# A change to a kernel

A Trainium2 kernel in raw Bass. Each change is traced through the code before it is run; then its result is given, and at the end why.

## The inputs

From the reference program:

~~~python
kernel_name = 'mk_gnn_preln_d1_gnn_r32_bf7e59'
~~~

The reference program's inputs, by name, type and shape:

~~~text
x: float32 [3125, 128]
src: int32 [103125]
dst: int32 [103125]
L0_gnn_Wq: float32 [2, 128, 128]
L0_gnn_bq: float32 [2, 128]
L0_gnn_Wk: float32 [2, 128, 128]
L0_gnn_bk: float32 [2, 128]
L0_gnn_Wv: float32 [2, 128, 128]
L0_gnn_bv: float32 [2, 128]
L0_gnn_Wo: float32 [2, 128, 128]
L0_gnn_bo: float32 [2, 128]
L0_gnn_Wpos: float32 [2, 128, 128]
L0_gnn_bpos: float32 [2, 128]
L0_gnn_Wdeg: float32 [2, 1, 128]
L0_gnn_bdeg: float32 [2, 128]
L0_gnn_ln1_g: float32 [2, 128]
L0_gnn_ln1_b: float32 [2, 128]
L0_gnn_ln2_g: float32 [2, 128]
L0_gnn_ln2_b: float32 [2, 128]
L0_gnn_W1: float32 [2, 128, 512]
L0_gnn_b1: float32 [2, 512]
L0_gnn_W2: float32 [2, 512, 128]
L0_gnn_b2: float32 [2, 128]
~~~

## The kernel

This version passes the check below. Parts that the changes do not touch are left out, as marked.

~~~python
from contextlib import ExitStack
import numpy as np
import concourse.bass as bass
from concourse import mybir
F32 = mybir.dt.float32
BF16 = mybir.dt.bfloat16
I32 = mybir.dt.int32
U32 = mybir.dt.uint32
U8 = mybir.dt.uint8
ALU = mybir.AluOpType
ACT = mybir.ActivationFunctionType
AX = mybir.AxisListType.X
ENG = mybir.EngineType
P = 128
# ... lines 15 to 17 left out
BLOCKS = -(-N // P)
# ... lines 19 to 21 left out
G = 4
RING = 8
OH = 8
OHT = 4
SEAMS = BLOCKS - 1
SEAM_GROUPS = SEAMS // G
MAIN_GROUPS = -(-(TILES - SEAMS) // G)
GROUPS = SEAM_GROUPS + MAIN_GROUPS
MAIN = MAIN_GROUPS * G
TILES_P = SEAMS + MAIN
HOTS = 2 * SEAM_GROUPS + MAIN_GROUPS
ROW_END, ROW_BEGIN, ROW_MAIN = 0, 32, 32 + SEAMS
SC = -(-(ROW_MAIN + MAIN) // P)
TC = -(-TILES_P // P)
BODY = 4
BODIES = HOTS // BODY
FC = FF // P
# ... lines 39 to 45 stand in the diff
HI = NP // LO
PAIR = 2
RANKED = BLOCKS - 1
CHUNK_SIZES = (3, 3, 3, 3, 3, 3, 3, 2, 2)
CHUNKS = [(sum(CHUNK_SIZES[:c]), size) for c, size in enumerate(CHUNK_SIZES)]
NCH = len(CHUNKS)
CB = max(CHUNK_SIZES)
def ready(c):
    last = CHUNKS[c][0] + CHUNKS[c][1]
    return GROUPS if last == BLOCKS else SEAM_GROUPS - (-(last * (MAIN - 2) // RANKED) // G)
READY = [ready(c) for c in range(NCH)]
# ... lines 57 to 72 left out
KV_PAIRS = [(b, min(2, BLOCKS - b)) for b in range(0, BLOCKS, 2)]
KV_EARLY = 4
# ... lines 75 to 79 left out
ROW_TILE = G - 1
# ... lines 81 to 88 left out
LATE = NCH - 2
# ... lines 90 to 94 left out
def parts_at(s, late):
    for c in range(NCH) if s < GROUPS else reversed(range(NCH)):
# ... lines 97 to 99 left out
            at = moved[0] if moved else -1 if at in late else at
        yield c, at
def step_of(n):
# ... lines 103 to 112 stand in the diff
def is_seam(n):
    return n % GROUPS < SEAM_GROUPS
def row_of(n, at_begin=False):
    g = n % GROUPS
    if g < SEAM_GROUPS:
        return (ROW_BEGIN if at_begin else ROW_END) + g * G
    return ROW_MAIN + (g - SEAM_GROUPS) * G
def hots(n):
    l, g = step_of(n)
    return range(l * HOTS + 2 * g, l * HOTS + 2 * g + 2) if g < SEAM_GROUPS else range(l * HOTS + SEAM_GROUPS + g, l * HOTS + SEAM_GROUPS + g + 1)
def group_of(m):
    l, h = divmod(m, HOTS)
    return l * GROUPS + (h // 2 if h < 2 * SEAM_GROUPS else h - SEAM_GROUPS)
def sums(n):
    return G + 1 if is_seam(n) else gathers(n)
def sums_by(n):
    return sum(sums(k) for k in range(n))
# ... lines 130 to 186 left out
def build(nc, x_in, src_flat, src_tiles, dst_tiles, dst_last, weights, out):
    with ExitStack() as ctx:
        def sb(name, shape, dt=F32):
            return ctx.enter_context(nc.sbuf_tensor(name, shape, dt))
        def sem(name):
# ... lines 192 to 197 stand in the diff
        ones3 = sb("ones3", [PARTS, P], BF16)
        ident = sb("ident", [P, P])
        eps = sb("eps", [P, 1])
        minus_p = sb("minus_p", [P, 1])
        plus_p = sb("plus_p", [P, 1])
        zeros = sb("zeros", [P, G * H])
# ... lines 204 to 211 left out
        kv_bias = sb("kv_bias", [P, KV])
# ... lines 213 to 221 left out
        loop_kv = sb("loop_kv", [P, 2, CB, KV])
# ... lines 223 to 233 left out
        srcidx = sb("srcidx", [P, SC * P], U32)
        rankrow = sb("rankrow", [1, SC * P], I32)
        relT = sb("relT", [P, 2, BODY, G * P], BF16)
# ... lines 237 to 242 stand in the diff
        prod = sb("prod", [P, G, D])
        att = sb("att", [P, 2, G * H])
        attc = sb("attc", [P, 2, G * H])
        attnan = sb("attnan", [P, 2, G * H], U8)
        msg = sb("msg", [P, 2, G, AGG])
# ... lines 248 to 260 left out
        after = sb("after", [BLOCKS, 1])
# ... lines 262 to 300 left out
        step_dst_f, step_src_f = (spare[:, k * SC * P:(k + 1) * SC * P] for k in range(2))
# ... lines 302 to 341 left out
        s_rows_f = sem("s_rows_f")
# ... lines 343 to 371 left out
        s_first_table = sem("s_first_table")
# ... lines 373 to 395 left out
        s_table = [sem(f"s_table{u}") for u in range(2)]
# ... lines 397 to 400 left out
        s_rel_bf = sem("s_rel_bf")
        s_rel_table = sem("s_rel_table")
        s_relT = [sem(f"s_relT{u}") for u in range(2)]
# ... lines 404 to 409 stand in the diff
        s_qe = sem("s_qe")
        s_prod = sem("s_prod")
        s_att = sem("s_att")
# ... lines 413 to 416 left out
        s_msg = sem("s_msg")
        s_agg_ps = sem("s_agg_ps")
        s_agg = sem("s_agg")
# ... lines 420 to 422 left out
        def bank_blocks(phase, c, what):
            return bank[TURN[phase, c, what][0]][:, 0:CHUNKS[c][1] * D].rearrange("p (b c) -> p b c", c=D)
# ... lines 425 to 432 left out
        def buffer(phase, c):
            return (phase * NCH + c) % 2
        def stored(phase, c):
            return 16 * sum(CHUNKS[k][1] for p in range(1, phase + 1) for k in range(NCH)
                            if buffer(p, k) == buffer(phase, c) and (p, k) <= (phase, c))
        def kv_of(b0, nb):
            at = [(first_b, t) for first_b, end_b, t in kv_nat if first_b <= b0 and b0 + nb <= end_b]
            first_b, t = at[0]
            return t[:, (b0 - first_b) * KV:(b0 - first_b + nb) * KV].rearrange("p (b c) -> p b c", c=KV)
        def moved(c):
            return 16 * sum(NAT[k][1] for k in range(c % 2, c + 1, 2))
        def turn_no(phase, c):
            return (phase - 1) * NCH + c + 1
        def last_p(c):
            return "pq" if c == NCH - 1 else f"p{CHUNKS[c][1] - 1}"
        def sum_ps(n, j):
            each = -(-sums(n) // 2)
# ... lines 450 to 455 stand in the diff
        perm_ps = bank[0][:, 3 * BLOCKS:4 * BLOCKS]
        deg_ps = bank[0][:, 2 * P:2 * P + BLOCKS]
        degsum_ps = bank[0][:, 3 * P:3 * P + 1]
        def by_block(t, n, size_of=BLOCKS):
            return t.unsqueeze(1).broadcast_to([P, n, size_of])
# ... lines 461 to 463 left out
        def read_ranks(engine, n):
            if is_seam(n):
                return read_block_ranks(engine, n % GROUPS * G, sums(n))
            return nc.values_load_multi_w_load_instructions(rankrow[0:1, row_of(n):row_of(n) + G], engines=(engine,), min_val=0, max_val=BLOCKS - 1,
                                                            skip_runtime_bounds_check_because="a count of the blocks whose steps have ended")[1]
        def read_perm(engine, b0, nb, top=BLOCKS - 1):
# ... lines 470 to 473 left out
        def _(sp):
# ... lines 475 to 492 left out
            def rel_rows(body):
# ... lines 494 to 496 left out
                to = relT[:, body % 2, :, :].rearrange("p r c -> p (r c)")
                if is_seam(group):
                    ends = row_of(group) - ROW_END
                    rows_of = rel_table[ROW_END:ROW_END + 2 * (ROW_BEGIN - ROW_END), :].rearrange("(a h s) e -> a h s e", a=1, h=2)
                    sp.dma_start(to.rearrange("p (h c) -> p h c", h=2),
                                 rows_of[:, :, ends:ends + 2 * G, :].rearrange("a h s e -> a h (s e)").broadcast_to([P, 2, 2 * G * P])).then_inc(s_relT[body % 2], 16)
                else:
# ... lines 504 to 509 stand in the diff
                sp.dma_start(row_src[0:1, i, :], step_src[row:row + 1, c * P:(c + 1) * P]).then_inc(s_row_src, 16)
            table = kv_table[0].rearrange("(b p) c -> p b c", p=P)
            for i in KV_ORDER:
                b0, nb = KV_PAIRS[i]
# ... lines 514 to 517 left out
                sp.dma_start(table[:, b0:b0 + nb, :], kv_of(b0, nb)).then_inc(s_first_table, 16)
            sp.wait_ge(s_row_src, 16 * len(ROW_GROUPS))
            for c, (b0, nb) in enumerate(NAT):
                ranks = read_block_ranks(ENG.SP, b0, nb)
                sp.wait_ge(*read(0, c, "q"))
                for j, r in enumerate(ranks):
# ... lines 524 to 528 left out
            def load_loops(c):
                b0, nb = CHUNKS[c]
                blocks = read_perm(ENG.SP, b0, nb)
                if c == 0:
                    sp.wait_ge(s_first_table, 16 * len(KV_PAIRS))
# ... lines 534 to 538 left out
            def load_x0():
                sp.wait_ge(s_x_ranked, 16 * BLOCKS)
                for b0, nb in NAT:
                    for j, r in enumerate(read_block_ranks(ENG.SP, b0, nb)):
                        sp.dma_start(x0[:, bass.ds(r, 1), :], by_block[:, b0 + j:b0 + j + 1, :]).then_inc(s_x0, 16)
            def store_table(l, c):
                b0, nb = CHUNKS[c]
                blocks = read_perm(ENG.SP, b0, nb)
                table = kv_table[l].rearrange("(b p) c -> p b c", p=P)
                for j, b in enumerate(blocks):
                    sp.wait_ge(*read(l, c, f"p{j}"))
                    sp.dma_start(table[:, bass.ds(b, 1), :], qkv[:, buffer(l, c), j:j + 1, D:3 * D]).then_inc(s_table[buffer(l, c)], 16)
            def store_out(c):
                b0, nb = CHUNKS[c]
                ranks = read_perm(ENG.SP, b0, min(nb, RANKED - b0), RANKED - 1)
                sp.wait_ge(*read(L, c, "y"))
                by_block = out[0:RANKED * P, :].rearrange("(b p) c -> p b c", p=P)
                for j, b in enumerate(ranks):
# ... lines 557 to 572 stand in the diff
                nodes = nc.values_load_multi_w_load_instructions(row_src[0:1, i, p0:p1], engines=(ENG.SP,), min_val=0, max_val=NP - 1,
                                                                 skip_runtime_bounds_check_because="the number of a node")[1]
                for p, node in zip(range(p0, p1), nodes):
                    sp.dma_start(kv_rows[p:p + 1, k % 2, :], kv_table[l][bass.ds(node, 1), :]).then_inc(s_kv_rows[k % 2], 16)
            for l in range(L):
                for s in range(SLOTS):
# ... lines 579 to 584 stand in the diff
                            fetch_rows(l, i, part)
                    if (l, s) == (0, 2 * BODY):
                        load_x0()
                    for c, at in parts_at(s, LATE_SP):
# ... lines 589 to 596 left out
        def _(pool):
            def iota(t, pattern, base, per_partition=0):
                pool.iota(t, pattern, base=base, channel_multiplier=per_partition, allow_small_or_imprecise_dtypes=True).then_inc(s_const, 1)
            iota(thr[:], [[P, BLOCKS - 1]], P)
            pool.memset(ones[:], 1.0).then_inc(s_const, 1)
            iota(digit, [[1, LO], [0, 2]], 0)
            iota(pinned[:, 0:RANKED], [[1, RANKED]], 0)
# ... lines 604 to 607 left out
            iota(plus_p[:], [[0, 1]], 0, 1)
            iota(backward[:], [[-1, BLOCKS]], BLOCKS - 1)
            iota(blockno, [[0, P]], 0, 1)
            pool.wait_ge(s_const, STEP_CONSTS - 1)
            pool.affine_select(out=ident[:], in_=ident[:], compare_op=ALU.not_equal, fill=1.0, base=0, pattern=[[-1, P]], channel_multiplier=1).then_inc(s_const, 1)
            iota(stepno[:], [[P, SC]], 0, 1)
            iota(main_no[:], [[P, SC]], 0, 1)
# ... lines 615 to 620 stand in the diff
            pool.affine_select(out=main_no[:, 0:1], in_=main_no[:, 0:1], compare_op=ALU.is_ge, fill=0.0, base=-ROW_MAIN, pattern=[[0, 1]], channel_multiplier=1).then_inc(s_const, 1)
            pool.affine_select(out=valid[:], in_=valid[:], compare_op=ALU.is_ge, fill=0.0, base=N - 1, pattern=[[-P, BLOCKS]], channel_multiplier=-1).then_inc(s_const, 1)
            for k, rows_of in enumerate((slice(0, LO), slice(LO, 2 * LO))):
                pool.wait_ge(s_const, CONSTS - 2 + k)
                pool.tensor_copy(halves[rows_of, LO:2 * LO], ident[rows_of, rows_of]).then_inc(s_const, 1)
            pool.wait_ge(s_const, CONSTS)
# ... lines 627 to 629 left out
            def split_bias():
                pool.wait_ge(*read(0, 0, "bias"))
# ... lines 632 to 638 left out
            for l in range(L):
                pool.wait_ge(s_w[l], 16)
                pool.tensor_copy(wdeg_wide[:, l, :], w[l][:, V_WDEG:V_WDEG + 1].broadcast_to([P, D])).then_inc(s_wdeg, 1)
# ... lines 642 to 646 left out
            pool.tensor_copy(step_dst_f, step_dst).then_inc(s_rows_f, 1)
            pool.tensor_copy(step_src_f, step_src).then_inc(s_rows_f, 1)
            pool.wait_ge(s_rows_f, 1)
            pool.wait_ge(s_block128, 1)
            by_step = step_dst_f.rearrange("p (c e) -> p c e", e=P)
            pool.tensor_tensor(by_step, by_step, block128[:].unsqueeze(2).broadcast_to([P, SC, P]), ALU.subtract).then_inc(s_rows_f, 1)
            pool.wait_ge(s_rows_f, 3)
# ... lines 654 to 659 left out
            for n in range(L * GROUPS):
                l, g = step_of(n)
                if n == 0:
                    pool.wait_ge(s_first_table, 16 * len(KV_PAIRS))
                elif g == 0:
                    for u in range(2):
                        c = NCH - 1 - u
                        pool.wait_ge(s_table[buffer(l, c)], stored(l, c))
                if n >= RING:
                    pool.wait_ge(s_msg, n - RING + 1)
                for j in range(pool_gathers(n)):
                    step = row_of(n, at_begin=True) + j
                    pool.indirect_dma_start(kvr[:, n % RING, j, :], None, kv_table[l], bass.IndirectOffsetOnAxis(ap=srcidx[:, step:step + 1], axis=0)).then_inc(s_kv[n % RING], 16)
        @program.tensor
        def _(pe):
# ... lines 675 to 684 left out
            pe.matmul(bank[0][:, 0:BLOCKS - 1], ones[:], count[:], start=True, stop=True).then_inc(s_first_ps, 1)
            def hist_step(k):
                pe.wait_ge(s_hist_oh, k + 1)
                buf = k % 2
                for t in range(HP):
                    two, e = t // 2 * PAIR, t % 2
                    mm = pe.matmul(counts_ps, oh_low[:, buf, two:two + PAIR, :, e].rearrange("p i n -> p (i n)"), oh_high[:, buf, two:two + PAIR, :, e].rearrange("p i n -> p (i n)"),
                                   start=k == 0 and t == 0, stop=k == HSTEPS - 1 and t == HP - 1)
                mm.then_inc(s_hist_mm, 1)
            def fold_bias():
                pe.wait_ge(s_const, CONSTS)
                claim(0, 0, "posT")
                for l in range(L):
                    pe.wait_ge(s_w[l], 16)
                    mm = pe.transpose(use(0, 0, "posT")[:, l * D:(l + 1) * D], w[l][:, W_POS:W_POS + D], ident[:])
                mm.then_inc(full(0, 0, "posT")[0], 1)
                pe.wait_ge(s_pos_bias, L)
                pe.wait_ge(s_wq, L)
                for l in range(L):
                    for r in range(3):
                        mm = pe.matmul(use(0, 0, "bias")[:, 3 * l + r:3 * l + r + 1], w[l][:, W_QKV + r * D:W_QKV + (r + 1) * D], pos_bias[:, l:l + 1], start=True, stop=True)
                mm.then_inc(full(0, 0, "bias")[0], 1)
# ... lines 707 to 722 left out
            def turn_rows(k):
                which, half = divmod(k, 2)
                rows_f = (step_dst_f, step_src_f)[which]
                pe.wait_ge(s_rows_f, (3, 2)[which])
                claim(0, k, "rows")
                for c in range(half * 4, min(SC, (half + 1) * 4)):
                    mm = pe.transpose(use(0, k, "rows")[:, c % 4 * P:(c % 4 + 1) * P], rows_f[:, c * P:(c + 1) * P], ident[:])
                mm.then_inc(full(0, k, "rows")[0], 1)
            def turn_nat(c):
# ... lines 732 to 734 left out
                for j in range(nb):
                    mm = pe.transpose(use(0, c, "T")[:, j * P:(j + 1) * P], xn_nat[:, b0 + j, :], ident[:])
                mm.then_inc(full(0, c, "T")[0], 1)
            def keys_values(i):
# ... lines 739 to 743 left out
                for j in range(nb):
                    o = use(0, i, "kv")[:, j * KV:(j + 1) * KV]
                    mm = pe.matmul(o, xnT_nat[:, (b0 + j) * P:(b0 + j + 1) * P], w[0][:, W_QKV + D:W_QKV + 3 * D], start=True, stop=i < KV_EARLY)
                    if i >= KV_EARLY:
                        mm = bias_row(o, 0, R_QKV + 1, 2)
# ... lines 749 to 753 left out
            def queries(c):
                b0, nb = NAT[c]
                claim(0, c, "q")
                for j in range(nb):
                    o = use(0, c, "q")[:, j * D:(j + 1) * D]
                    pe.matmul(o, xnT_nat[:, (b0 + j) * P:(b0 + j + 1) * P], w[0][:, W_QKV:W_QKV + D], start=True, stop=False)
                    mm = bias_row(o, 0, R_QKV)
# ... lines 761 to 797 left out
            for h in range(2):
                mm = pe.matmul(deg_ps, halves[:, (1 - h) * LO:(3 - h) * LO], counts[:, h::2], start=h == 0, stop=h == 1)
# ... lines 800 to 816 left out
            def turn(phase, c, which):
                if which == "out":
                    pe.wait_ge(s_norm, (phase - 1) * NCH + c + 1)
# ... lines 820 to 824 left out
                for j in range(CHUNKS[c][1]):
                    mm = pe.transpose(bank_cols(phase, c, which)[:, j * P:(j + 1) * P], xn[:, buffer(phase, c), j, :], ident[:])
                mm.then_inc(full(phase, c, which)[0], 1)
            def project(phase, c, j):
# ... lines 829 to 832 left out
                pe.matmul(o, xnT[:, buffer(phase, c), j * P:(j + 1) * P], w[phase][:, W_QKV:W_QKV + 3 * D], start=False, stop=True).then_inc(full(phase, c, f"p{j}")[0], 1)
            def project_last(phase, c):
                for j in range(CHUNKS[c][1]):
# ... lines 836 to 839 left out
                    pe.matmul(o, xnT[:, buffer(phase, c), j * P:(j + 1) * P], w[phase][:, W_QKV + D:W_QKV + 3 * D], start=False, stop=True).then_inc(full(phase, c, f"p{j}")[0], 1)
                claim(phase, c, "pq")
                for j in range(CHUNKS[c][1]):
                    o = use(phase, c, "pq")[:, j * D:(j + 1) * D]
                    bias_row(o, phase, R_QKV, 1, begins=True)
                    mm = pe.matmul(o, xnT[:, buffer(phase, c), j * P:(j + 1) * P], w[phase][:, W_QKV:W_QKV + D], start=False, stop=True)
                mm.then_inc(full(phase, c, "pq")[0], 1)
            def attention_out(phase, c):
                l = phase - 1
                claim(phase, c, "o")
                for j in range(CHUNKS[c][1]):
# ... lines 851 to 853 left out
                    mm = pe.matmul(o, xnT[:, buffer(phase, c), j * P:(j + 1) * P], w[l][:, W_O:W_O + D], start=False, stop=True)
                mm.then_inc(full(phase, c, "o")[0], 1)
            def hidden(phase, c, f):
# ... lines 857 to 859 left out
                pe.matmul(bank_cols(phase, c, f"f{f}"), w[l][:, W_1 + f * P:W_1 + (f + 1) * P], xnT[:, buffer(phase, c), 0:CHUNKS[c][1] * P], start=True, stop=True).then_inc(full(phase, c, f"f{f}")[0], 1)
            def ff_out(phase, c, blocks, done):
# ... lines 862 to 864 left out
                for j in blocks:
                    o = bank_blocks(phase, c, "y")[:, j, :]
                    bias_row(o, l, R_2, begins=True)
                    for f in range(FC):
                        if j == 0:
                            pe.wait_ge(*read(phase, c, f"f{f}"))
                        mm = pe.matmul(o, hT[:, f, j * P:(j + 1) * P], w[l][:, W_2 + f * D:W_2 + (f + 1) * D], start=False, stop=f == FC - 1)
                if done:
                    mm.then_inc(full(phase, c, "y")[0], 1)
# ... lines 874 to 902 left out
            def edge_q(n):
# ... lines 904 to 907 left out
                for j in range(gathers(n)):
                    for h, m in enumerate(hots(n)):
                        mm = pe.matmul(bank[2][:, j * D:(j + 1) * D], onehotT[:, m % OHT, j, :],
                                       q[:, bass.ds(ranks[j + h], 1), :].rearrange("p a c -> p (a c)"), start=h == 0, stop=h == len(hots(n)) - 1)
                mm.then_inc(s_qe, 1)
            def edge_sum(n):
                pe.wait_ge(s_msg, n + 1)
                pe.wait_ge(s_den, n + 1)
                pe.wait_ge(s_oh, hots(n)[-1] + 1)
                for k in range(sums(n)):
                    of = [(m, k - h) for h, m in enumerate(hots(n)) if 0 <= k - h < G]
# ... lines 919 to 924 stand in the diff
                if l:
                    pe.wait_ge(s_q, l * NCH)
                else:
                    for u in range(2):
                        pe.wait_ge(s_q_ranked[u], moved(NATS - 1 - (NATS - 1 - u) % 2))
                edge_q(l * GROUPS)
                for s in range(SLOTS):
                    n = l * GROUPS + s
                    if s + 1 < GROUPS:
# ... lines 934 to 939 stand in the diff
            def root_var(s_var, var, source, target, s_done):
                act.wait_ge(s_var, var)
                act.activation(target, source, ACT.Sqrt, bias=eps[:]).then_inc(s_done, 1)
            act.wait_ge(s_digits_i, 1)
            act.copy(low, low_i).then_inc(s_digits, 1)
            act.wait_ge(s_digits_i, 2)
            act.copy(high, high_i).then_inc(s_digits, 1)
            act.wait_ge(s_const, CONSTS)
            for b in range(BLOCKS):
# ... lines 949 to 952 left out
                act.activation(xn_nat[:, b, :], x_raw[:, b, :], ACT.Square, bias=x_raw[:, b, 0:1], scale=-1.0, accum_out=x_sums[:, 1, b:b + 1]).then_inc(s_squares_in, 1)
# ... lines 954 to 956 left out
            def rectify(b0, b1):
                for b in range(b0, b1):
                    act.activation(x_nat[:, b, :], x_raw[:, b, :], ACT.Relu, bias=shift[:, b:b + 1], scale=rstd[:, b:b + 1], accum_out=x_sums[:, 0, b:b + 1]).then_inc(s_relu, 1)
# ... lines 960 to 967 left out
            def first_layer_norm(h):
# ... lines 969 to 971 left out
                for b in range(b0, b1):
                    act.activation(xn_nat[:, b, :], x_nat[:, b, :], ACT.Identity, bias=shift[:, b:b + 1], scale=rstd[:, b:b + 1]).then_inc(s_xn_nat, 1)
            def untranspose_nat(c):
                cols = slice(NAT[c][0] * P, (NAT[c][0] + NAT[c][1]) * P)
                act.wait_ge(*full(0, c, "T"))
                act.activation(xnT_nat[:, cols], bank[TURN[0, c, "T"][0]][:, 0:cols.stop - cols.start], ACT.Identity,
                               bias=w[0][:, V_B1:V_B1 + 1], scale=w[0][:, V_G1:V_G1 + 1]).then_inc(read(0, c, "T")[0], 1)
            def keep_rows(k):
                act.wait_ge(*full(0, k, "rows"))
                cols = slice(k % 2 * 4 * P, min(SC, (k % 2 + 1) * 4) * P)
                act.copy((rel, srcidx)[k // 2][:, cols], bank[TURN[0, k, "rows"][0]][:, 0:cols.stop - cols.start]).then_inc(read(0, k, "rows")[0], 1)
            def keep_degree(l):
                act.wait_ge(*full(0, l, "u"))
                act.copy(u_deg[:, l, :], bank[TURN[0, l, "u"][0]][:, 0:3 * D]).then_inc(read(0, l, "u")[0], 1)
# ... lines 986 to 990 left out
            act.copy(wposT, bank[TURN[0, 0, "posT"][0]][:, 0:L * D].rearrange("p (l c) -> p l c", l=L)).then_inc(read(0, 0, "posT")[0], 1)
# ... lines 992 to 1005 left out
            act.copy(bias_parts[:], bank[TURN[0, 0, "biasT"][0]][0:PARTS * L * RC, 0:D]).then_inc(read(0, 0, "biasT")[0], 1)
# ... lines 1007 to 1009 left out
            act.copy(kv_bias[:], bank[TURN[0, 0, "wide"][0]][:, 0:KV]).then_inc(read(0, 0, "wide")[0], 1)
# ... lines 1011 to 1013 left out
            act.activation(degstd[:], degsum_ps, ACT.Sqrt, scale=1.0 / (N - 1)).then_inc(s_degstd, 1)
            def loop1_exp(c):
                b0, nb = CHUNKS[c]
                act.wait_ge(s_loop1_att, c + 1)
                act.activation(loops[:, b0:b0 + nb, D:AGG], loop_att[:, b0 * H:(b0 + nb) * H].rearrange("p (b h) -> p b h", h=H), ACT.Exp).then_inc(s_loop1_ex, 1)
            def untranspose(phase, c, which):
# ... lines 1020 to 1022 left out
                if which == "out":
                    act.copy(target, bank_cols(phase, c, which)).then_inc(s_done, 1)
                elif which == "ln2":
                    wl = w[phase - 1]
                    act.activation(target, bank_cols(phase, c, which), ACT.Identity, bias=wl[:, V_B2:V_B2 + 1], scale=wl[:, V_G2:V_G2 + 1]).then_inc(s_done, 1)
                else:
                    wl = w[phase]
                    act.activation(target, bank_cols(phase, c, which), ACT.Identity, bias=wl[:, V_B1:V_B1 + 1], scale=wl[:, V_G1:V_G1 + 1]).then_inc(s_done, 1)
            def keep_queries(phase, c):
                act.wait_ge(*read(phase, c, last_p(c)))
                act.copy(blocks_of(q, c), qkv[:, buffer(phase, c), 0:CHUNKS[c][1], 0:D]).then_inc(s_q, 1)
            def loop_exp(phase, c):
                b0, nb = CHUNKS[c]
                act.wait_ge(s_loop_att, turn_no(phase, c))
                act.activation(agg[:, b0:b0 + nb, D:AGG], loop_att[:, b0 * H:(b0 + nb) * H].rearrange("p (b h) -> p b h", h=H), ACT.Exp).then_inc(s_loop_ex, 1)
            def gelu(phase, c, f):
# ... lines 1039 to 1042 left out
                elif f == 0 and phase > 1:
                    act.wait_ge(*full(phase - 1, NCH - 1, "y"))
                act.activation(hT[:, f, 0:nb * P], bank_cols(phase, c, f"f{f}"), ACT.Gelu, bias=w[l][:, V_FF + f:V_FF + f + 1]).then_inc(read(phase, c, f"f{f}")[0], 1)
# ... lines 1046 to 1073 left out
            def edge_spread(n):
                for h, m in enumerate(hots(n)):
                    r = 2 * h + n % GROUPS % 2 if is_seam(n) else m % BODY
                    if m % BODY == 0:
                        act.wait_ge(s_relT[m // BODY % 2], 16 * (m // BODY // 2 + 1))
                    if m:
                        act.wait_ge(s_ohT, m)
                    act.activation(apart[:], relT[:, m // BODY % 2, r, :], ACT.Abs, bias=minus_p[:]).then_inc(s_apart, 1)
                    act.wait_ge(s_apart, m + 1)
# ... lines 1083 to 1088 stand in the diff
                act.activation(ex[:, 0:t * H], attc[:, n % 2, 0:t * H], ACT.Exp).then_inc(s_ex, 1)
# ... lines 1090 to 1095 stand in the diff
                keep_degree(l)
            for l in range(L):
                for s in range(SLOTS):
                    n = l * GROUPS + s
                    if s < GROUPS:
# ... lines 1101 to 1106 stand in the diff
        @program.vector
        def _(dve):
            links = [0]
            def link(instruction):
# ... lines 1111 to 1113 left out
            def hist_digit(k, oh, values, count_of):
                shape = [P, HP, count_of, 2]
                of_step = values[:, k * HT:(k + 1) * HT].rearrange("p (q e) -> p q e", e=2)
                return dve.tensor_tensor(oh[:, k % 2, :, :, :], digit[:, 0:count_of, :].unsqueeze(1).broadcast_to(shape), of_step.unsqueeze(2).broadcast_to(shape), ALU.is_equal)
# ... lines 1118 to 1156 left out
            def place_steps():
# ... lines 1158 to 1160 left out
                dve.tensor_copy(blockrank[:], bank[0][0:1, BLOCKS:2 * BLOCKS]).then_inc(s_blockrank, 1)
# ... lines 1162 to 1164 left out
                dve.wait_ge(s_const, CONSTS)
# ... lines 1166 to 1194 left out
            def position_bias():
                dve.wait_ge(*full(0, 0, "bias"))
                added = bank[TURN[0, 0, "bias"][0]][:, 0:L * 3].rearrange("p (l c) -> p l c", l=L)
                dve.tensor_tensor(bias_col[:, :, R_QKV:R_QKV + 3], bias_col[:, :, R_QKV:R_QKV + 3], added, ALU.add).then_inc(read(0, 0, "bias")[0], 1)
            def fold_positions(l):
                dve.wait_ge(*full(0, l, "fold"))
                dve.tensor_tensor(w[l][:, W_QKV:W_QKV + 3 * D], w[l][:, W_QKV:W_QKV + 3 * D], bank[TURN[0, l, "fold"][0]][:, 0:3 * D], ALU.add).then_inc(read(0, l, "fold")[0], 1)
# ... lines 1202 to 1242 left out
            def add_degrees(i):
                b0, nb = KV_PAIRS[i]
                k = TURN[0, i, "kv"][0]
                to = kv_of(b0, nb)
# ... lines 1247 to 1294 left out
            def attention_norm(phase, c):
# ... lines 1296 to 1302 left out
                dve.reciprocal(rsum[:, b0:b0 + nb, :], agg[:, b0:b0 + nb, D:AGG]).then_inc(s_rsum, 1)
                dve.wait_ge(s_rsum, m)
                dve.tensor_tensor(by_head(xn[:, buffer(phase, c), 0:nb, :]), by_head(blocks_of(agg[:, :, 0:D], c)),
                                  rsum[:, b0:b0 + nb, :].unsqueeze(3).broadcast_to([P, nb, H, HD]), ALU.mult).then_inc(s_norm, 1)
# ... lines 1307 to 1313 left out
            def qkv_out(phase, c, j):
                k = TURN[phase, c, f"p{j}"][0]
                dve.wait_ge(*full(phase, c, f"p{j}"))
                if j == 0:
# ... lines 1318 to 1320 left out
                    if c >= 2:
                        dve.wait_ge(s_table[buffer(phase, c)], stored(phase, c - 2))
                r = CHUNKS[c][0] + j
                dve.scalar_tensor_tensor(out=qkv[:, buffer(phase, c), j, :], in0=u_deg[:, phase, :], scalar=deg[:, 1, r:r + 1], in1=bank[k][:, 0:3 * D], op0=ALU.mult, op1=ALU.add).then_inc(s_read[k], 1)
            def qkv_out_last(phase, c):
# ... lines 1326 to 1328 left out
                dve.wait_ge(s_table[buffer(phase, c)], stored(phase, c - 2))
                for j in range(nb):
                    k = TURN[phase, c, f"p{j}"][0]
                    dve.wait_ge(*full(phase, c, f"p{j}"))
                    dve.scalar_tensor_tensor(out=qkv[:, buffer(phase, c), j, D:3 * D], in0=u_deg[:, phase, D:3 * D], scalar=deg[:, 1, b0 + j:b0 + j + 1], in1=bank[k][:, 0:KV], op0=ALU.mult, op1=ALU.add).then_inc(s_read[k], 1)
# ... lines 1334 to 1353 left out
            def loop_values(phase, c):
                b0, nb = CHUNKS[c]
                dve.wait_ge(s_loop_ex, turn_no(phase, c))
                dve.tensor_tensor(by_head(agg[:, b0:b0 + nb, 0:D]), by_head(qkv[:, buffer(phase, c), 0:nb, 2 * D:3 * D]),
                                  agg[:, b0:b0 + nb, D:AGG].unsqueeze(3).broadcast_to([P, nb, H, HD]), ALU.mult).then_inc(s_agg0, 1)
# ... lines 1359 to 1362 left out
            def loop1_values(c):
                b0, nb = CHUNKS[c]
                dve.wait_ge(s_loop1_ex, c + 1)
                dve.tensor_tensor(by_head(loops[:, b0:b0 + nb, 0:D]), by_head(loop_kv[:, c % 2, 0:nb, D:KV]),
                                  loops[:, b0:b0 + nb, D:AGG].unsqueeze(3).broadcast_to([P, nb, H, HD]), ALU.mult).then_inc(s_loop1, 1)
# ... lines 1368 to 1402 left out
            def edge_onehot(n):
                for h, m in enumerate(hots(n)):
                    row = row_of(n, at_begin=h == 1)
                    if m >= OH:
                        dve.wait_ge(s_agg_ps, group_of(m - OH) + 1)
                    dve.tensor_tensor(onehot[:, m % OH, :, :], iota_ps.unsqueeze(1).broadcast_to([P, G, P]),
                                      rel[:, row:row + G].unsqueeze(2).broadcast_to([P, G, P]), ALU.is_equal).then_inc(s_oh, 1)
# ... lines 1410 to 1416 stand in the diff
                    dve.tensor_tensor(prod[:, t, :], kv_rows[:, k % 2, 0:D], bank[2][:, t * D:(t + 1) * D], ALU.mult)
                dve.tensor_tensor(prod[:, 0:t, :], kvr[:, n % RING, 0:t, 0:D], bank[2][:, 0:t * D].rearrange("p (j c) -> p j c", c=D), ALU.mult).then_inc(s_prod, 1)
            def edge_att(n):
                dve.wait_ge(s_prod, n + 1)
                t = gathers(n)
                dve.tensor_reduce(att[:, n % 2, 0:t * H], prod[:, 0:t, :].rearrange("p j (h d) -> p (j h) d", d=HD), AX, ALU.add).then_inc(s_att, 1)
            def edge_clip(n):
                dve.wait_ge(s_att, n + 1)
                cols = slice(0, gathers(n) * H)
                dve.tensor_tensor(attnan[:, n % 2, cols], att[:, n % 2, cols], att[:, n % 2, cols], ALU.not_equal)
                dve.tensor_scalar(attc[:, n % 2, cols], att[:, n % 2, cols], -50.0, 50.0, ALU.max, ALU.min).then_inc(s_clip, 1)
            def edge_guard(n):
                dve.wait_ge(s_clip, n + 1)
                cols = slice(0, gathers(n) * H)
# ... lines 1431 to 1437 stand in the diff
                dve.tensor_tensor(by_head(msg[:, n % 2, 0:t, 0:D]), by_head(kvr[:, n % RING, 0:t, D:KV]),
                                  ex[:, 0:t * H].rearrange("p (j h) -> p j h", h=H).unsqueeze(3).broadcast_to([P, t, H, HD]), ALU.mult).then_inc(s_msg, 1)
            def edge_add(n, j, ranks):
                if j == 0:
                    dve.wait_ge(s_agg_ps, n + 1)
                dve.wait_ge(s_agg, sums_by(n) + j)
                target = agg[:, bass.ds(ranks[j], 1), :].rearrange("p a c -> p (a c)")
                dve.tensor_tensor(target, target, sum_ps(n, j), ALU.add).then_inc(s_agg, 1)
            def edge_iteration(n):
                g = n % GROUPS
                ranks = read_ranks(ENG.DVE, n - 2) if g >= 2 else None
                def add(j):
# ... lines 1450 to 1476 left out
            for c in range(NATS):
# ... lines 1478 to 1481 left out
                elif c == 3:
                    dve.wait_ge(s_degR_ps, 1)
                    dve.tensor_copy(deg[:, 1, :], degR_ps).then_inc(s_degR, 1)
                    dve.wait_ge(s_first_table, 16 * len(KV_PAIRS))
# ... lines 1486 to 1496 left out
            for l in range(L):
                if l:
                    dve.wait_ge(s_agg0, l * NCH)
# ... lines 1500 to 1546 left out
~~~

## The check

Each version is built for the chip and then run in the instruction-level simulator with its race detector on. The run must end, and the outputs must be finite and agree with the reference within bounds. A version can fail by a data race, a semaphore race, a deadlock, NaN or inf, wrong values, a read of memory that it has not written, or a refusal by the build. The simulator fills memory that was never written with NaN and refuses most reads of bytes that still belong to an earlier tile.

## Change 1, to the kernel above

~~~diff
--- before.py
+++ after.py
@@ -39,7 +39,7 @@
 COUNT_CONSTS = 2
 HIST_CONSTS = 3
 STEP_CONSTS = 12
-CONSTS = 26
+CONSTS = 27
 KV = 2 * D
 AGG = D + H
 LO = 64
@@ -103,10 +103,26 @@
     return n // GROUPS, n % GROUPS
 def gathers(n):
     return min(G, TILES - n % GROUPS * G)
+PICK_GROUPS = [28 + 25 * i for i in range(7)]
+PICK_AHEAD = BLOCKS + 3
+def by_pick(n):
+    return n % GROUPS in PICK_GROUPS
+def pick_turn(n):
+    l, g = step_of(n)
+    return l * len(PICK_GROUPS) + PICK_GROUPS.index(g)
+def pick_at(n):
+    l, g = step_of(n)
+    for i, to in enumerate(PICK_GROUPS):
+        if 0 <= g - (to - PICK_AHEAD) < BLOCKS:
+            return l * len(PICK_GROUPS) + i, g - (to - PICK_AHEAD)
+    return None, None
+def pick_group(k):
+    l, i = divmod(k, len(PICK_GROUPS))
+    return l * GROUPS + PICK_GROUPS[i]
 def by_rows(n):
     return n % GROUPS in ROW_GROUPS
 def pool_gathers(n):
-    return gathers(n) - by_rows(n)
+    return gathers(n) - by_rows(n) - by_pick(n)
 def row_turn(n):
     l, g = step_of(n)
     return l * len(ROW_GROUPS) + ROW_GROUPS.index(g)
@@ -192,6 +208,7 @@
             return ctx.enter_context(nc.semaphore(name))
         bank = [ctx.enter_context(nc.psum_tensor(f"bank{i}", [P, 512], F32)) for i in range(8)]
         kv_table = [nc.dram_tensor(f"kv_table{l}", [NP, KV], F32, kind="Internal").ap() for l in range(L)]
+        pick_table = nc.dram_tensor("pick_table", [len(PICK_GROUPS), P], F32, kind="Internal").ap()
         rel_table = nc.dram_tensor("rel_table", [SC * P, P], BF16, kind="Internal").ap()
         iota_free = sb("iota_free", [P, P])
         ones = sb("ones", [P, P])
@@ -237,6 +254,11 @@
         apart = sb("apart", [P, G * P], BF16)
         kvr = sb("kvr", [P, RING, G, KV])
         kv_rows = sb("kv_rows", [P, 2, KV])
+        pick_src = sb("pick_src", [P, 2, P])
+        pick_kv = sb("pick_kv", [P, 2, KV])
+        pick_apart = sb("pick_apart", [P, P], BF16)
+        pick_hot = sb("pick_hot", [P, 2, P])
+        minus_node = sb("minus_node", [P, BLOCKS])
         row_src = sb("row_src", [1, len(ROW_GROUPS), P], I32)
         onehot = sb("onehot", [P, OH, G, P])
         onehotT = sb("onehotT", [P, OHT, G, P])
@@ -404,6 +426,13 @@
         s_apart = sem("s_apart")
         s_kv = [sem(f"s_kv{r}") for r in range(RING)]
         s_row_src = sem("s_row_src")
+        s_pick_table = sem("s_pick_table")
+        s_pick_src = [sem(f"s_pick_src{u}") for u in range(2)]
+        s_pick_kv = [sem(f"s_pick_kv{u}") for u in range(2)]
+        s_pick_apart = sem("s_pick_apart")
+        s_pick_hot = sem("s_pick_hot")
+        s_picked = sem("s_picked")
+        s_pick_kept = sem("s_pick_kept")
         s_kv_rows = [sem(f"s_kv_rows{u}") for u in range(2)]
         s_oh = sem("s_oh")
         s_ohT = sem("s_ohT")
@@ -450,6 +479,7 @@
             return bank[4 + 2 * (n % 2) + j // each][:, j % each * AGG:(j % each + 1) * AGG]
         ex = bank[0][:, G * H:2 * G * H]
         iota_ps = bank[0][:, P:2 * P]
+        picked = bank[0][:, 2 * P:4 * P]
         counts_ps = bank[2][:, 0:2 * HI]
         degT_ps = bank[2][0:BLOCKS, P:2 * P]
         degR_ps = bank[2][:, 2 * P:2 * P + BLOCKS]
@@ -504,6 +534,10 @@
                     sp.dma_start(to, rel_table[row_of(group):row_of(group) + BODY * G, :].rearrange("(a s) e -> a (s e)", a=1).broadcast_to([P, BODY * G * P])).then_inc(s_relT[body % 2], 16)
             rel_rows(0)
             rel_rows(1)
+            sp.wait_ge(s_rows_f, 2)
+            for i, g in enumerate(PICK_GROUPS):
+                c, row = divmod(row_of(g, at_begin=True) + ROW_TILE, P)
+                sp.dma_start(pick_table[i:i + 1, :], step_src_f[row:row + 1, c * P:(c + 1) * P]).then_inc(s_pick_table, 16)
             sp.wait_ge(s_rows, 16 * 2 * SC)
             for i, g in enumerate(ROW_GROUPS):
                 c, row = divmod(row_of(g, at_begin=True) + ROW_TILE, P)
@@ -557,16 +591,32 @@
                     sp.dma_start(by_block[:, bass.ds(b, 1), :], x[:, b0 + j:b0 + j + 1, :]).then_inc(s_out, 16)
                 if blocks_by(c) == BLOCKS:
                     sp.dma_start(out[RANKED * P:N, :], x[0:TAIL, RANKED, :]).then_inc(s_out, 16)
+            def table_done(l):
+                if l == 0:
+                    sp.wait_ge(s_first_table, 16 * len(KV_PAIRS))
+                else:
+                    for u in range(2):
+                        c = NCH - 1 - u
+                        sp.wait_ge(s_table[buffer(l, c)], stored(l, c))
+            def load_pick(k, b):
+                l, i = divmod(k, len(PICK_GROUPS))
+                if b == 0:
+                    if i == 0:
+                        table_done(l)
+                    if k == 0:
+                        sp.wait_ge(s_pick_table, 16 * len(PICK_GROUPS))
+                    if k >= 2:
+                        sp.wait_ge(s_pick_hot, BLOCKS * (k - 1))
+                    sp.dma_start(pick_src[:, k % 2, :], pick_table[i:i + 1, :].broadcast_to([P, P])).then_inc(s_pick_src[k % 2], 16)
+                m = k * BLOCKS + b
+                if m >= 2:
+                    sp.wait_ge(s_picked, m - 1)
+                sp.dma_start(pick_kv[:, m % 2, :], kv_table[l].rearrange("(b p) c -> b p c", p=P)[b, :, :]).then_inc(s_pick_kv[m % 2], 16)
             def fetch_rows(l, i, part):
                 k = l * len(ROW_GROUPS) + i
                 if part == 0:
                     if i == 0:
-                        if l == 0:
-                            sp.wait_ge(s_first_table, 16 * len(KV_PAIRS))
-                        else:
-                            for u in range(2):
-                                c = NCH - 1 - u
-                                sp.wait_ge(s_table[buffer(l, c)], stored(l, c))
+                        table_done(l)
                     if k >= 2:
                         sp.wait_ge(s_msg, (k - 2) // len(ROW_GROUPS) * GROUPS + ROW_GROUPS[(k - 2) % len(ROW_GROUPS)] + 1)
                 p0, p1 = part * ROWS_A_SLOT, min(P, (part + 1) * ROWS_A_SLOT)
@@ -579,6 +629,10 @@
                     for body in range(2, L * BODIES):
                         if s < GROUPS and group_of((body - 1) * BODY - 1) - 1 == l * GROUPS + s:
                             rel_rows(body)
+                    if s < GROUPS:
+                        k, b = pick_at(l * GROUPS + s)
+                        if k is not None:
+                            load_pick(k, b)
                     for i, g in enumerate(ROW_GROUPS):
                         part = s - (g - 3 - ROW_SLOTS)
                         if 0 <= part < ROW_SLOTS:
@@ -615,6 +669,7 @@
             iota(number[:], [[1, BLOCKS]], 0)
             iota(iota_free[:], [[1, P]], 0)
             iota(minus_p[:], [[0, 1]], 0, -1)
+            iota(minus_node[:], [[-P, BLOCKS]], 0, -1)
             for t, value in ((valid[:], 1.0), (ones3[:], 1.0), (eps[:], 1e-5), (zeros[:], 0.0), (halves, 0.0)):
                 pool.memset(t, value).then_inc(s_const, 1)
             pool.wait_ge(s_const, CONSTS - 4)
@@ -919,6 +974,13 @@
                     for m, j in of:
                         mm = pe.matmul(sum_ps(n, k), onehot[:, m % OH, j, :], msg[:, n % 2, j, :], start=(m, j) == of[0], stop=(m, j) == of[-1])
                 mm.then_inc(s_agg_ps, 1)
+            def pick(k, b):
+                m = k * BLOCKS + b
+                if b == 0 and k:
+                    pe.wait_ge(s_pick_kept, k)
+                pe.wait_ge(s_pick_hot, m + 1)
+                pe.wait_ge(s_pick_kv[m % 2], 16 * (m // 2 + 1))
+                pe.matmul(picked, pick_hot[:, m % 2, :], pick_kv[:, m % 2, :], start=b == 0, stop=b == BLOCKS - 1).then_inc(s_picked, 1)
             pe.wait_ge(s_rankrow, 16)
             pe.wait_ge(s_degR, 1)
             for l in range(L):
@@ -934,6 +996,9 @@
                         edge_q(n + 1)
                     if 1 <= s <= GROUPS:
                         edge_sum(n - 1)
+                        k, b = pick_at(n - 1)
+                        if k is not None:
+                            pick(k, b)
                     dense_parts(l + 1, s)
         @program.scalar
         def _(act):
@@ -1083,6 +1148,22 @@
                     if m >= OHT:
                         act.wait_ge(s_qe, group_of(m - OHT) + 1)
                     act.activation(onehotT[:, m % OHT, :, :].rearrange("p j e -> p (j e)"), apart[:], ACT.Relu, bias=1.0, scale=-1.0).then_inc(s_ohT, 1)
+            def pick_hots(k, b):
+                m = k * BLOCKS + b
+                if b == 0:
+                    act.wait_ge(s_pick_src[k % 2], 16 * (k // 2 + 1))
+                if m:
+                    act.wait_ge(s_pick_hot, m)
+                act.activation(pick_apart[:], pick_src[:, k % 2, :], ACT.Abs, bias=minus_node[:, b:b + 1]).then_inc(s_pick_apart, 1)
+                act.wait_ge(s_pick_apart, m + 1)
+                if m >= 2:
+                    act.wait_ge(s_picked, m - 1)
+                act.activation(pick_hot[:, m % 2, :], pick_apart[:], ACT.Relu, bias=1.0, scale=-1.0).then_inc(s_pick_hot, 1)
+            def pick_keep(n):
+                k = pick_turn(n)
+                act.wait_ge(s_picked, BLOCKS * (k + 1))
+                act.wait_ge(s_msg, n - RING + 1)
+                act.copy(kvr[:, n % RING, ROW_TILE, :], picked).then_inc(s_pick_kept, 1)
             def edge_exp(n):
                 act.wait_ge(s_attc, n + 1)
                 t = gathers(n)
@@ -1090,6 +1171,7 @@
                 if n >= 2:
                     act.wait_ge(s_agg_ps, n - 1)
                 act.activation(msg[:, n % 2, 0:t, D:AGG], attc[:, n % 2, 0:t * H].rearrange("p (j h) -> p j h", h=H), ACT.Exp).then_inc(s_den, 1)
+            act.wait_ge(s_pick_table, 16 * len(PICK_GROUPS))
             edge_spread(0)
             edge_spread(1)
             for l in range(1, L):
@@ -1101,6 +1183,11 @@
                         edge_exp(n)
                         if s + 2 < GROUPS:
                             edge_spread(n + 2)
+                        k, b = pick_at(n)
+                        if k is not None:
+                            pick_hots(k, b)
+                        if s + 2 < GROUPS and by_pick(n + 2):
+                            pick_keep(n + 2)
                     dense_parts(l + 1, s)
                     if l + 1 < L and s - BASE[-1] in ACT_NEXT:
                         edge_spread((l + 1) * GROUPS + ACT_NEXT.index(s - BASE[-1]))
@@ -1410,7 +1497,9 @@
             def edge_prod(n):
                 dve.wait_ge(s_kv[n % RING], landed(n))
                 dve.wait_ge(s_qe, n + 1)
-                t = pool_gathers(n)
+                t = gathers(n) - by_rows(n)
+                if by_pick(n):
+                    dve.wait_ge(s_pick_kept, pick_turn(n) + 1)
                 if by_rows(n):
                     k = row_turn(n)
                     dve.wait_ge(s_kv_rows[k % 2], 16 * P * (k // 2 + 1))
@@ -1431,7 +1520,7 @@
                 dve.copy_predicated(attc[:, n % 2, cols], attnan[:, n % 2, cols], zeros[:, cols]).then_inc(s_attc, 1)
             def edge_msg(n):
                 dve.wait_ge(s_ex, n + 1)
-                t = pool_gathers(n)
+                t = gathers(n) - by_rows(n)
                 if by_rows(n):
                     dve.tensor_tensor(by_head(msg[:, n % 2, t:t + 1, 0:D]), by_head(kv_rows[:, row_turn(n) % 2:row_turn(n) % 2 + 1, D:KV]),
                                       ex[:, t * H:(t + 1) * H].rearrange("p (j h) -> p j h", h=H).unsqueeze(3).broadcast_to([P, 1, H, HD]), ALU.mult)
~~~

### Trace

1. Hunks in order.
 - `CONSTS` goes from 26 to 27.
 - `PICK_GROUPS`, `pick_at`, `pick_turn` are new, and `pool_gathers` loses one gather in a pick group.
 - DRAM `pick_table` [7,128] is new.
 - SBUF gains `pick_src`, `pick_kv`, `pick_apart`, `pick_hot`, `minus_node`.
 - Nine semaphores are added.
 - `picked` is bank 0, columns 2P to 4P.
 - SP copies seven rows of `step_src_f` to `pick_table`, then runs `load_pick` per slot; `table_done` is factored out.
 - Pool adds one iota.
 - PE adds `pick`.
 - ACT adds a wait on `s_pick_table`, plus `pick_hots` and `pick_keep`.
 - DVE `edge_prod` and `edge_msg` use `gathers(n) - by_rows(n)`, with a wait on `s_pick_kept`.

2. Constants. The new iota stands after the wait on `STEP_CONSTS - 1`, so that count is untouched. After `wait_ge(s_const, CONSTS - 4)` come `main_no`, `valid` and two `halves` copies: CONSTS-3, -2, -1, 0. The shown waits `CONSTS - 2 + k` become 25 and 26, which match. ACT waits for `CONSTS` before it reads `minus_node`. Closed.

3. Sizes. `CHUNK_SIZES` sums to 25 = BLOCKS, so PICK_AHEAD = 28. The windows start at 0, 25, ..., 150 and the last ends at 174, so they do not overlap. Pick groups are 28, 53, ..., 178, all past the six seam groups. With `D` one partition width, `picked` is 256 columns, equal to KV, and ends at column 512. SBUF growth is 1024 + 2048 + 256 + 1024 + 100 = 4452 bytes a partition. Neither the full SBUF total nor the semaphore total can be formed.

4. Is the right row stored? For g=28 the step is `row_of(g, at_begin=True) + ROW_TILE`, the step whose `srcidx` column j=3 Pool would have used. `step_src_f` is the float copy that gets transposed into `srcidx`. The in-place subtract touches only `step_dst_f`. `s_rows_f` at 2 means both copies are done, the threshold that PE already uses for the source. Closed.

5. Is `step_src_f` overwritten while the DMA reads it? It lies in `spare`, whose definition is left out. ACT waits for `s_pick_table` at 112 before `edge_spread(0)`, its first `onehotT` write. If `spare` is another tile, the deciding line is unseen.

6. The arithmetic. `minus_node[p,b]` = -(128b + p), so `Abs(src + minus_node)` is 0 only at the node. bf16 rounding leaves every integer distance of 1 or more at least 1, so `Relu(1 - x)` gives exactly 0 or 1. `matmul(picked, pick_hot, pick_kv)` contracts over nodes and leaves [edge, KV]. Over b = 0..24 exactly one term is non-zero. Would a NaN in a padded row of the last block spoil it? The table stores cover all P partitions of every block, so the bytes are written. `edge_q` already multiplies zeros by whole `q` blocks made from the same normalised rows, so NaN there would already reach the result. No new NaN source is seen.

7. Double buffers, by turns.
 - `pick_kv`: DMA m waits `s_picked >= m - 1`, so matmul m-2 is complete. That matmul waited for `16 * (m // 2 + 1)` at its own index, so one DMA per semaphore is in flight.
 - `pick_hot`: ACT waits `s_picked >= m - 1` as well.
 - `pick_apart`: write m waits `s_pick_hot >= m`, so its previous reader is complete; the Relu waits `s_pick_apart >= m + 1`.
 - `pick_src`: load k=2 waits `s_pick_hot >= 25`, all of turn 0; k=13 would wait for 300, turns 0 to 11. Correct parity.

8. `picked` reuse. The last matmul of turn 0, m=24, is issued at PE slot 25. `pick_keep(28)` runs at ACT slot 26 and waits for `s_picked >= 25` and `s_msg >= 21`. PE slot 26 issues m=25 with start and first waits `s_pick_kept >= 1`. Read and overwrite are ordered.

9. Does slot 26 deadlock? ACT slot 26 first runs `edge_exp(26)`, which needs `s_attc` 27, hence `edge_q(26)`, issued at PE slot 25. Its `s_agg_ps >= 25` is met by `edge_sum(24)`, also at slot 25. `edge_spread(28)` needs about `s_qe` 25. `pick_hots(1,1)`, m=26, needs `s_picked >= 25`, satisfied by m=24, and not m=25. Then `pick_keep` releases PE. At ACT slot 27, m=27 needs `s_picked >= 26`, available once PE passes. No cycle.

10. SP now runs close to PE. At slot s, load m waits for matmul m-2, at PE slot s-1. `rel_rows` for a main body starting at G0 is issued at slot G0-6 and used at ACT slot G0-2, so it is early enough. The body for groups 4 and 5 is issued at slot 0, the next one at slot 2 for group 6, used at ACT slot 4. `table_done(1)` stands at layer 1 slot 0, after the layer-0 loop has issued all its stores. A stall could come from `LATE_SP` or `ROW_SLOTS`, whose values are left out; SP issues `load_pick(s)` before the dense parts of that slot, and PE needs it only at s+1.

11. `kvr` slot 28 % 8 = 4, tile 3. ACT waits `s_msg >= 21`, so message 20, its last reader, is complete. Pool's later gather for n=36 waits `s_msg >= 29`. DVE waits `s_pick_kept >= pick_turn(n) + 1` before `prod`, and `edge_msg(28)` follows that through `s_ex`. With t=4 it covers tiles 0 to 3. `landed` is left out; it must count by `pool_gathers`, and the old row path had the same need. Overlap of `PICK_GROUPS` with `ROW_GROUPS` cannot be settled, since the latter is left out.

12. Bank 0. `degsum_ps` and `deg_ps` lie under `picked`; the first is read by ACT before its edge loop, which produces `s_pick_hot` 1. The second feeds the chain ending in `s_degR`, which PE waits on before layer 0. Start clears bits over the bank, not data, by the PSUM page of the Trainium skill, so `ex` and `iota_ps` keep their bytes. Would another start in bank 0 break the 25-matmul sum? The shown edge matmuls use banks 2 and 4 to 7, and a dense 384-column result in bank 0 would destroy `iota_ps`. No such write is seen.

13. Bank collision? PE writes `picked` while DVE may read `iota_ps` or ACT write `ex` in bank 0; no semaphore separates them. The same skill page says that this collides on the chip, different columns included. Byte ranges are disjoint: 256 to 511 against `iota_ps` at 128 to 255 and `ex` below it. ACT's `ex` write and DVE's `edge_onehot` read already share this bank in the starting kernel; their order in `edge_iteration` is left out. That suggests a check by bytes, but does not settle the case of a PE write. This stays the main risk.

14. Weighing. Every new buffer has a closing wait, counts match and the one-hot selection is exact. The riskiest access is the accumulating write to `picked` in bank 0: its reuse is closed by `pe.wait_ge(s_pick_kept, k)`, its bank sharing only by disjoint bytes. Hidden space, `spare` and `ROW_GROUPS` are lesser risks. The forecast is a pass, with a bank conflict as the first alternative.

Verdict before the run: it passes the check (chance of passing: 71 in 100).

### Result

The version failed with a data race.

~~~text
PsumBankConflict: PSUM bank conflict (core 0): PE WRITE(bank0) and the earlier DVE READ(bank0) both use PSUM bank 0, partitions 0-31, and nothing orders them: the earlier instruction is DVE instruction #180 and engine PE is only synchronized with DVE instructions through #175.
Prior Instruction I-50304 : DVE TensorTensor out=[dt.float32@onehot_set+3584:[[4096, 128], [1, 512]]] in=[dt.float32@bank0_set+128:[[512, 128], [0, 4], [1, 128]], dt.float32@rel_set+44:[[896, 128], [1, 4], [0, 128]]] op=AluOpType.is_equal  update:S[s_oh]++1
Current Instruction I-23143 :  PE Matmult wait:S[s_pick_kv0]>=16 out=[dt.float32@bank0_set+256:[[512, 128], [1, 256]]] in=[dt.float32@pick_kv_set:[[512, 128], [1, 256]], dt.float32@pick_hot_set:[[256, 128], [1, 128]]] start_tensor_calc=True stop_tensor_calc=False tile_size=(128, 128) tile_position=(0, 0)  update:S[s_picked]++1
~~~

## Trying a fix

Step 13 named this as its main risk. The Matmult with `start_tensor_calc=True` is `pick(0, 0)`, at bank 0 column 256; DVE #180 is `edge_onehot` reading `iota_ps` at column 128, past PE's #175. Repair: clear bank 0 of `iota_ps` reads and of `ex`.

~~~diff
--- before.py
+++ after.py
@@ -478,5 +478,5 @@
             each = -(-sums(n) // 2)
             return bank[4 + 2 * (n % 2) + j // each][:, j % each * AGG:(j % each + 1) * AGG]
-        ex = bank[0][:, G * H:2 * G * H]
+        ex = sb("ex_sb", [P, G * H])
         iota_ps = bank[0][:, P:2 * P]
         picked = bank[0][:, 2 * P:4 * P]
@@ -1493,5 +1493,5 @@
                     if m >= OH:
                         dve.wait_ge(s_agg_ps, group_of(m - OH) + 1)
-                    dve.tensor_tensor(onehot[:, m % OH, :, :], iota_ps.unsqueeze(1).broadcast_to([P, G, P]),
+                    dve.tensor_tensor(onehot[:, m % OH, :, :], iota_free[:].unsqueeze(1).broadcast_to([P, G, P]),
                                       rel[:, row:row + G].unsqueeze(2).broadcast_to([P, G, P]), ALU.is_equal).then_inc(s_oh, 1)
             def edge_prod(n):
~~~

In the printed edge code bank 0 then holds only `picked`, ordered by `s_picked` and `s_pick_kept`. The semaphores around `ex` serve its SBUF copy as well. The risks are that `iota_free` is likely, but not visibly, intact and equal to `iota_ps`, that SBUF must hold `G * H` more fp32 values a partition, and that left-out lines, such as `landed` or dense uses of bank 0, hide another fault. A pass is more likely than not. Chance of passing: 70 in 100.

The patched version passed the check.

The run confirms that the reported conflict is gone, that the outputs agree with the reference and that SBUF holds the new `ex_sb`; the patched version was not run on a chip. That `iota_free` equals `iota_ps` was a guess at left-out lines, which the agreeing values support. The patch cures the fault and keeps all picks, giving up only the PSUM places of two operands. The move of `ex` was not tested alone.

## Why change 1 failed

The rule comes from the message and agrees with the PSUM page of the Trainium skill: two engines on one bank and quadrant need an order, whatever columns they touch. Before the change, the printed edge matmuls wrote only banks 2 and 4 to 7, so no PE write there could meet the reads of `iota_ps`. On a chip, overlapping accesses would do harm too: the page reports PSUM_COLLISION and bad data even at disjoint columns.

The trace in hindsight. Step 13 went wrong. It found the pair, noted "no semaphore separates them", and recalled that different columns still collide. It then let "That suggests a check by bytes" outweigh the rule, inferring this from ACT's `ex` write and DVE's `iota_ps` read in the starting kernel. That is a different engine pair, and its order in `edge_iteration` is not printed, so it supports no inference about a PE write. Step 14 repeated the error with "its bank sharing only by disjoint bytes".

Comparing waits would have shown the gap: at its first pick PE has waited for `s_oh` 2, from `hots(0)[-1] + 1`, while the first wait on PE inside `edge_onehot`, under `if m >= OH`, comes at m=8. Those two waits leave hot 7 free to read bank 0 during pick 0. PE's other waits on DVE also cover whatever DVE issued before the instructions that they count, and `edge_iteration`, which places hot 7, is left out. The message decides it: the read with `rel_set+44`, row 44, is hot 7, at #180, and PE is synchronized only through #175.

Step 12 ordered the earlier reads of `degsum_ps` and `deg_ps` in time, but for `ex` and `iota_ps` it asked only about bits, bytes and another start in bank 0, never about access in time. Its byte check holds but answers another question. In the patched version the printed edge code no longer touches either `ex` or `iota_ps` in bank 0, so both pairs of step 13 are gone. Step 13 also left out DVE's read of `ex` in `edge_msg` against the PE write, and ACT's read of `picked` in `pick_keep` against DVE's reads of `ex` and `iota_ps`; the patch removes these pairs too.

To carry over. When a change adds an access by TensorE, ScalarE or VectorE to a PSUM bank that another of these engines reads or writes, find a wait, or a chain of waits, that orders each such pair sharing a 32-partition quadrant; disjoint columns order nothing.
